# A change to a kernel

A Trainium2 kernel in raw Bass. Each change is traced through the code before it is run; then its result is given, and at the end why.

## The inputs

The reference program's inputs, by name, type and shape:

~~~text
L0_attn_x: float32 [4, 256, 256]
L0_attn_q_kernel: float32 [16, 256, 128]
L0_attn_kv_kernel: float32 [2, 8, 256, 128]
L0_attn_out_kernel: float32 [16, 128, 256]
L0_attn_q_norm_scale: float32 [128]
L0_attn_k_norm_scale: float32 [128]
L0_ffn_w_gate: float32 [256, 1024]
L0_ffn_w_up: float32 [256, 1024]
L0_ffn_w_down: float32 [1024, 256]
L1_attn_W_K: float32 [16, 128, 256]
L1_attn_W_Q: float32 [16, 128, 256]
L1_attn_W_V: float32 [16, 128, 256]
L1_attn_W_O: float32 [256, 2048]
L1_ffn_W1: float32 [1024, 256]
L1_ffn_W2: float32 [256, 1024]
L1_ffn_W3: float32 [1024, 256]
~~~

## The kernel

This version passes the check below. Parts that the changes do not touch are left out, as marked.

~~~python
from contextlib import ExitStack
import concourse.bass as bass
from concourse import mybir
F32 = mybir.dt.float32
F32R = mybir.dt.float32r
BF16 = mybir.dt.bfloat16
ALU = mybir.AluOpType
ACT = mybir.ActivationFunctionType
AX_X = mybir.AxisListType.X
P = 128
D = 256
NC = D // P
TOK = 1024
TILES = TOK // P
DH = 128
PAIRS = 8
UNITS = 8 * PAIRS
HID = 1024
LN_EPS = 1e-5
RMS_EPS = 1e-6
ATTN_SCALE = 0.08838834764831845
ROPE_BASE = 10000.0
LOW = -3.0e38
MASKED = -1.0e30
WA = (1024, 1536)
WA_FFN = 2048
# ... lines 27 to 32 stand in the diff
    return it is not None or 0 <= c < UNITS
def need(eng, sem, it, c, per=1):
    if it is not None:
        eng.wait_ge(sem, it * (LOOP_STEP * per // 1) + c)
    elif c > 0:
        eng.wait_ge(sem, c)
def need_pairs(eng, sem, it, c, per_pair):
    if it is not None:
        eng.wait_ge(sem, it * (2 * per_pair) + c)
    elif c > 0:
        eng.wait_ge(sem, c)
def build(nc, x_in, wa, wax, wb, wdown0, w2t, consts, scales, out):
    with ExitStack() as ctx:
        def sb(name, shape, dt=F32):
            return ctx.enter_context(nc.sbuf_tensor(name, shape, dt))
        def sem(name):
            return ctx.enter_context(nc.semaphore(name))
        bank = [ctx.enter_context(nc.psum_tensor(f"bank{i}", [P, 512], F32)) for i in range(8)]
        S_BANK, PJ_BANK, TQ_BANK, PT_BANK, O_BANK, OP_BANK = 0, 2, 4, 5, 6, 7
# ... lines 52 to 54 left out
        raw_a = sb("raw_a", [P, 2, 1536])
        raw_b = sb("raw_b", [P, 2, WB_FFN])
        a_w = [[sb(f"a_{part}{s}", [P, WA_FFN], F32R) for part in ("hi", "lo")] for s in range(2)]
        b_w = [[sb(f"b_{part}{s}", [P, WB_FFN], F32R) for part in ("hi", "lo")] for s in range(2)]
# ... lines 59 to 64 left out
        rowmax = sb("rowmax", [P, 2, 2])
        negmax = sb("negmax", [P, 2, 2])
        rowsum = sb("rowsum", [P, 4, 2])
        rinv = sb("rinv", [P, 4, 2])
        squares = sb("squares", [P, 384])
        sumsq = sb("sumsq", [P, 2, 3])
        meansq = sb("meansq", [P, 2, 3])
        rms_r = sb("rms_r", [P, TILES, 3])
        rot_a = sb("rot_a", [P, 2, 384])
        rot_b = sb("rot_b", [P, 2, 384])
        cos_t = sb("cos_t", [P, 2, 3, DH])
        sin_t = sb("sin_t", [P, 2, 3, DH])
# ... lines 77 to 85 stand in the diff
        ln_stats = sb("ln_stats", [P, 2, 6])
        ln_mv = sb("ln_mv", [P, TILES, 2])
        ln_ve = sb("ln_ve", [P, TILES])
        ln_r = sb("ln_r", [P, TILES])
        gate = sb("gate", [P, 2, 512])
# ... lines 91 to 103 stand in the diff
                 "proj", "vproj", "qkev", "vev", "sq", "ss", "ms", "rp", "rot", "radd", "roped", "tq", "tqev",
                 "a0hi", "a0", "ahi", "a", "bhi", "b")
        at = [{n: sem(f"L{L}_{n}") for n in names} for L in range(2)]
        raw_as = [[sem(f"L{L}_raw_a{s}") for s in range(2)] for L in range(2)]
        raw_bs = [[sem(f"L{L}_raw_b{s}") for s in range(2)] for L in range(2)]
        fnames = ("whi", "w", "gate", "up", "silu", "h", "abs", "cmp", "hs", "hi", "lo", "down", "xadd")
        ff = [{n: sem(f"F{f}_{n}") for n in fnames} for f in range(2)]
        s_bf, s_w2hi, s_w2lo, s_hadmm, s_hadev = (sem(n) for n in ("butterfly", "w2_hi_made", "w2_lo_made", "had_product", "w2_made"))
        s_out = sem("stored")
        def ffn_pieces(f):
            rest, main = WA_FFN - WA[f], WA[f]
# ... lines 115 to 119 left out
        pieces = [ffn_pieces(f) for f in range(2)]
        def pieces_until(f, last):
            return max(i + 1 for i, p in enumerate(pieces[f]) if p[0] == last)
        def ln_dve_stats(dve, st, t):
            i = 8 * st + t
            nc.vector.bn_stats(ln_stats[:, t % 2, :], x[:, t, :]).then_inc(ln["stats"], 1)
            dve.wait_ge(ln["stats"], i + 1)
            nc.vector.bn_aggr(ln_mv[:, t, :], ln_stats[:, t % 2, :]).then_inc(ln["mv"], 1)
            dve.wait_ge(ln["mv"], i + 1)
            nc.vector.tensor_scalar(ln_ve[:, t:t + 1], ln_mv[:, t, 1:2], LN_EPS, None, ALU.add).then_inc(ln["ve"], 1)
        def ln_pool(pool, st, t):
            i = 8 * st + t
            pool.wait_ge(ln["ve"], i + 1)
            nc.gpsimd.tensor_tensor(ln_r[:, t:t + 1], ln_ve[:, t:t + 1], neg_half[:, 0:1], ALU.pow).then_inc(ln["r"], 1)
        def ln_dve_scale(dve, st, t):
            i = 8 * st + t
            dve.wait_ge(ln["r"], i + 1)
            if i >= 4:
                dve.wait_ge(ln["turned"], i - 3)
            nc.vector.tensor_scalar(xn[:, t % 4, :], x[:, t, :], ln_mv[:, t, 0:1], ln_r[:, t:t + 1],
                                    ALU.subtract, ALU.mult).then_inc(ln["xn"], 1)
        def ln_pe(pe, st, t, bk):
            i = 8 * st + t
            pe.wait_ge(ln["xn"], i + 1)
            for c in range(NC):
                mm = pe.transpose(bank[bk][:, c * P:(c + 1) * P], xn[:, t % 4, c * P:(c + 1) * P], ident)
            mm.then_inc(ln["turned"], 1)
        def ln_act(act, st, t, bk):
            i = 8 * st + t
            act.wait_ge(ln["turned"], i + 1)
            src = bank[bk][:, 0:D].rearrange("p (c t) -> p c t", c=NC)
            nc.scalar.copy(xT[0][:, :, t * P:(t + 1) * P], src).then_inc(ln["hi"], 1)
        def ln_dve_lo(dve, st, t, bk):
            i = 8 * st + t
            dve.wait_ge(ln["hi"], i + 1)
            src = bank[bk][:, 0:D].rearrange("p (c t) -> p c t", c=NC)
            nc.vector.tensor_tensor(xT[1][:, :, t * P:(t + 1) * P], src, xT[0][:, :, t * P:(t + 1) * P].bitcast(F32),
                                    ALU.subtract).then_inc(ln["lo"], 1)
        def pe_slot(pe, L, it, c):
# ... lines 159 to 175 left out
            if live(it, m):
# ... lines 177 to 181 left out
                for i, (h, (l, r)) in enumerate([(h, p) for h in range(2) for p in PASSES]):
                    mm = pe.matmul(bank[OP_BANK][:, 0:D], enc[l][:, h, t * P:(t + 1) * P],
# ... lines 184 to 186 left out
            if live(it, m):
# ... lines 188 to 197 left out
                if L == 0:
                    need(pe, s["rot"], it, m - 1)
                    for i, (g, (l, r)) in enumerate([(g, p) for g in range(NC) for p in PASSES]):
                        mm = pe.matmul(ps[:, :], xT[l][:, g, t * P:(t + 1) * P], a_w[slot][r][:, g * 512:(g + 1) * 512],
                                       start=i == 0, stop=i == 5)
                else:
                    half, w = t // 4, t % 4
                    need(pe, s["qkev"], it, m - 1)
                    for i, (g, (l, r)) in enumerate([(g, p) for g in range(NC) for p in PASSES]):
                        mm = pe.matmul(ps[:, :], a_w[slot][l][:, g * 768 + w * P:g * 768 + (w + 1) * P],
                                       xT[r][:, g, half * 512:(half + 1) * 512], start=i == 0, stop=i == 5)
                mm.then_inc(s["proj"], 1)
            if L == 1:
                m = c + 5
                if live(it, m):
# ... lines 213 to 216 left out
                    for i, (g, (l, r)) in enumerate([(g, p) for g in range(NC) for p in PASSES]):
                        mm = pe.matmul(bank[TQ_BANK][:, 0:D], xT[l][:, g, t * P:(t + 1) * P],
# ... lines 219 to 292 left out
        def dve_slot(dve, L, it, c):
# ... lines 294 to 306 left out
                nc.vector.tensor_tensor(x[:, t, :], bank[OP_BANK][:, 0:D], x[:, t, :], ALU.add).then_inc(s["opadd"], 1)
# ... lines 308 to 313 left out
            if live(it, m):
                w = m % 8
                need(dve, s["ehi"], it, m + 1)
                dst = slice((w // 2) * D, (w // 2 + 1) * D)
# ... lines 318 to 359 left out
        def split(hi, lo, src, eng, s_hi, wait, s_lo):
            nc.gpsimd.tensor_tensor(hi, src, zero[:, 0:1].broadcast_to(list(src.shape)), ALU.add).then_inc(s_hi, 1)
            wait()
            nc.gpsimd.tensor_tensor(lo, src, hi.bitcast(F32), ALU.subtract).then_inc(s_lo, 1)
        def pool_slot(pool, L, it, c):
# ... lines 365 to 380 left out
            if (it is not None or 0 <= m < 64) and m % 2 == 0:
                pair, part = m // 8 + 1, m % 8 // 2
                w, slot = WA[L] // 4, pair % 2
                if part == 0:
# ... lines 385 to 388 left out
                    if L == 1 and it is None and pair == 1:
                        pool.wait_ge(ff[0]["up"], 16)
                cs = slice(part * w, (part + 1) * w)
# ... lines 392 to 395 left out
            if (it is not None or -8 <= m < 56) and m % 2 == 0:
                pair, part = m // 8 + 1, m % 8 // 2
                w, slot = WB // 4, pair % 2
                if part == 0:
                    need_pairs(pool, raw_bs[L][slot], it, 16 * (pair // 2 + 1), 8)
                    need(pool, s["op"], it, 8 * (pair - 1))
                    if L == 1 and it is None and pair == 0:
                        pool.wait_ge(ff[0]["down"], 12)
                    if L == 1 and it is None and pair == 1:
                        pool.wait_ge(ff[0]["down"], 16)
                cs = slice(part * w, (part + 1) * w)
# ... lines 407 to 421 stand in the diff
            base = 16 * f + 8
            for j in range(4):
                i = 4 * k + j
                r = i % 3
                if j == 0:
                    pe.wait_ge(ln["lo"], base + 4 * (th + 1))
                    if k < 2:
                        if k == 0:
                            pe.wait_ge(L["a"], 32)
                        pe.wait_ge(s["w"], pieces_until(f, "x0" if t == 0 else "x1"))
                if i >= 3:
                    pe.wait_ge(s["silu"], i - 2)
                    pe.wait_ge(s["h"], i - 2)
                elif i == 0:
                    pe.wait_ge(L["max"], 2 * UNITS)
                elif i == 1:
# ... lines 438 to 444 stand in the diff
                        c0 = g * HID + up * 512 + j * P
# ... lines 446 to 451 stand in the diff
            for tt in range(4):
                d = 4 * k + tt
                if tt == 0:
                    pe.wait_ge(s["hi"], 4 * k + 4)
# ... lines 456 to 540 stand in the diff
            dve.wait_ge(s["silu"], i + 1)
            dve.wait_ge(s["up"], i + 1)
            if i == 0:
                dve.wait_ge(at[f]["scores"], UNITS)
            if k >= 2:
                dve.wait_ge(s["hi"], 4 * k - 4)
# ... lines 547 to 552 stand in the diff
            dve.wait_ge(s["down"], d + 1)
            nc.vector.tensor_tensor(x[:, t, :], bank[6 + d % 2][:, 0:D], x[:, t, :], ALU.add).then_inc(s["xadd"], 1)
            if f == 0 and k % 2 == 1:
                dve.wait_ge(s["xadd"], d + 1)
# ... lines 557 to 617 stand in the diff
            if ring == "a":
                pool.wait_ge(raw_as[f][slot], 16 * (load // 2 + 1))
                if what == "a9":
                    pool.wait_ge(L["proj"], UNITS)
                    if f == 1:
                        pool.wait_ge(L["vproj"], UNITS)
                source, dst = raw_a[:, slot, src:src + 512], a_w[slot]
            else:
                pool.wait_ge(L["op"], UNITS - 8 * (1 - slot))
                if f == 0:
                    pool.wait_ge(raw_bs[0][slot], 16 * (load // 2 + 1))
                    source = raw_b[:, slot, src:src + 512]
                else:
                    pool.wait_ge(s_hadev, 4)
                    a = 4 * slot + src // D
                    source = w2_a[:, a:a + 2, :].rearrange("p a d -> p (a d)")
                dst = b_w[slot]
# ... lines 635 to 646 stand in the diff
            for j in range(4):
                pool.wait_ge(s["hi"], 4 * k + j + 1)
                pool.wait_ge(s["down"], 4 * k) if k else pool.wait_ge(at[0]["op"], UNITS)
# ... lines 650 to 662 stand in the diff
                    slot = pair % 2
                    if L == 1 and it is None and pair < 2:
                        sp.wait_ge(ff[0]["w"], pieces_until(0, f"x{pair}"))
                        sp.wait_ge(ff[0]["w"], pieces_until(0, f"b{pair}"))
                    if it is None and pair == 2:
                        sp.wait_ge(s["a0"], 1 if L == 0 else 4)
                    else:
                        need_pairs(sp, s["a"], it, 4 * (pair - 2), 4)
                    n = pair if it is None else it * 2 + pair
                    if not (L == 0 and it is None and pair == 0):
                        sp.dma_start(raw_a[:, slot, 0:WA[L]], wa[L][n]).then_inc(raw_as[L][slot], 16)
                    if it is not None or pair < PAIRS:
                        need_pairs(sp, s["b"], it, 4 * (pair - 1), 4)
                        sp.dma_start(raw_b[:, slot, 0:WB], wb[L][n]).then_inc(raw_bs[L][slot], 16)
                for pair in range(4):
                    load(None, pair)
# ... lines 679 to 684 stand in the diff
                sp.wait_ge(s["a"], 32)
                sp.dma_start(raw_a[:, 0, 0:rest], wax[L][0]).then_inc(raw_as[L][0], 16)
                if L == 0:
                    for h in range(2):
                        sp.wait_ge(s["b"], 28 + 4 * h)
                        sp.dma_start(raw_b[:, h, :], wdown0[h]).then_inc(raw_bs[0][h], 16)
                sp.wait_ge(ff[L]["w"], pieces_until(L, "a9"))
                sp.dma_start(raw_a[:, 1, 0:rest], wax[L][1]).then_inc(raw_as[L][1], 16)
            o_v = out.rearrange("(t p) d -> p t d", p=P)
            sp.wait_ge(ff[1]["xadd"], 8)
            sp.dma_start(o_v[:, 0:4, :], x[:, 0:4, :]).then_inc(s_out, 16)
            for t in range(4, 8):
                sp.wait_ge(ff[1]["xadd"], 8 + t + 1)
                sp.dma_start(o_v[:, t, :], x[:, t, :]).then_inc(s_out, 16)
            sp.wait_ge(s_out, 5 * 16)
        @block.gpsimd
        def _(pool):
            nc.gpsimd.memset(zero[:, :], 0.0).then_inc(s_zero, 1)
# ... lines 703 to 831 stand in the diff
    had = np.ones((1, 1), np.float32)
    while had.shape[0] < P:
        had = np.block([[had, had], [had, -had]])
    past, window = i[None, :] <= i[:, None], i[None, :] > i[:, None]
    low = np.float32(MASKED)
    tri = np.where(past, np.float32(0), low)
    win = np.where(window, np.float32(0), low)
    mask0 = np.concatenate([tri, win, tri], 1)
    mask1 = np.concatenate([tri, np.zeros((P, P)), tri], 1)
    frac = np.arange(0, DH, 2, dtype=np.float32) / np.float32(DH)
    timescale = (np.float32(ROPE_BASE) ** frac).astype(np.float32)
    angle = np.arange(2 * P, dtype=np.float32)[:, None] / timescale
# ... lines 844 to 850 stand in the diff
    from concourse.bass_utils import run_bass_kernel_spmd
    a = {n: np.asarray(v) for n, v in inputs.items()}
    def rows(w):
        return w.reshape(NC, P, -1).transpose(1, 0, 2)
    q, kv = a["L0_attn_q_kernel"], a["L0_attn_kv_kernel"]
    pairs0 = [rows(np.concatenate([q[2 * p], q[2 * p + 1], kv[0, p], kv[1, p]], 1)).reshape(P, -1) for p in range(PAIRS)]
    wq, wk, wv = (a[f"L1_attn_W_{n}"].transpose(0, 2, 1) for n in "QKV")
    pairs1 = [rows(np.concatenate([wq[2 * p], wk[2 * p], wq[2 * p + 1], wk[2 * p + 1], wv[2 * p], wv[2 * p + 1]], 1))
# ... lines 859 to 869 left out
    w2t = a["L1_ffn_W2"].T.reshape(8, P, D).transpose(1, 0, 2).reshape(P, -1)
# ... lines 871 to 885 left out
~~~

## The check

Each version is built for the chip and then run in the instruction-level simulator with its race detector on. The run must end, and the outputs must be finite and agree with the reference within bounds. A version can fail by a data race, a semaphore race, a deadlock, NaN or inf, wrong values, a read of memory that it has not written, or a refusal by the build. The simulator fills memory that was never written with NaN and refuses most reads of bytes that still belong to an earlier tile.

## Change 1, to the kernel above

~~~diff
--- before.py
+++ after.py
@@ -27,6 +27,7 @@
 WB = 512
 WB_FFN = 1024
 FIRST_SLOT, LOOP_FROM, LOOP_STEP, LOOPS, LAST_SLOT = -5, 11, 16, 3, 70
+FIRST_TAIL = UNITS - 8 + 7
 HI_HI, HI_LO, LO_HI = (0, 0), (0, 1), (1, 0)
 PASSES = (HI_HI, HI_LO, LO_HI)
 def live(it, c):
@@ -77,9 +78,9 @@
         cst = sb("cst", [P, 1536])
         scl = sb("scl", [P, 4, DH])
         ident = cst[:, 0:128]
-        mask = [cst[:, 256:640], cst[:, 640:1024]]
-        cos_c = cst[:, 1024:1280].rearrange("p (i d) -> p i d", i=2)
-        sin_c = cst[:, 1280:1536].rearrange("p (i d) -> p i d", i=2)
+        mask = [cst[:, 768:1152], cst[:, 1152:1536]]
+        cos_c = cst[:, 256:512].rearrange("p (i d) -> p i d", i=2)
+        sin_c = cst[:, 512:768].rearrange("p (i d) -> p i d", i=2)
         had_r = sb("had_r", [P, P], F32R)
         zero = sb("zero", [P, 1])
         neg_half = sb("neg_half", [P, TILES])
@@ -91,13 +92,14 @@
         hid = qk[:, :, :].rearrange("p (b h) t -> p b (h t)", b=2).rearrange("p b (j t) -> p b j t", j=4)
         mag = v[:, 0, :, :].rearrange("p t d -> p (t d)").rearrange("p (j t) -> p j t", j=4)
         cmp = sb("cmp", [P, 6, 512], BF16)
-        cnt = sb("cnt", [P, 2, 512], BF16)
+        cnt = sb("cnt", [P, 4, 512], BF16)
         encf = [e[:, :, :].rearrange("p h t -> p (h t)").rearrange("p (j t) -> p j t", j=4) for e in enc]
         w2_a = sb("w2_a", [P, 8, D])
         w2_b = v[:, 1, :, :]
         w2_s = [sb("w2_hi", [P, 512], F32R), sb("w2_lo", [P, 512], F32R)]
         s_x = [sem(f"x_loaded{i}") for i in range(4)]
-        s_cst, s_scl, s_w2 = sem("consts_loaded"), sem("scales_loaded"), sem("w2_loaded")
+        s_ident, s_rope, s_mask = sem("identity_loaded"), sem("rotation_loaded"), sem("masks_loaded")
+        s_scl, s_w2 = sem("scales_loaded"), sem("w2_loaded")
         s_zero, s_half, s_tab, s_scq, s_hadr = (sem(n) for n in ("zero_set", "half_set", "tables_made", "qscale_made", "had_copied"))
         ln = {n: sem("ln_" + n) for n in ("stats", "mv", "ve", "r", "xn", "turned", "hi", "lo")}
         names = ("scores", "max", "nb", "exp", "rinv", "pnorm", "pt", "ptev", "pv", "ehi", "elo", "op", "opadd",
@@ -407,15 +409,17 @@
                 done = 4 * pair + part + 1
                 split(b_w[slot][0][:, cs], b_w[slot][1][:, cs], raw_b[:, slot, cs], pool, s["bhi"],
                       lambda: need_pairs(pool, s["bhi"], it, done, 4), s["b"])
-        def slots(eng, L, body, tail):
+        def slots(eng, L, body, head, tail):
             for c in range(FIRST_SLOT, LOOP_FROM):
                 body(eng, L, None, c)
+                if c < FIRST_SLOT + 4:
+                    head(c - FIRST_SLOT + 4)
             with eng.Fori(0, LOOPS) as it:
                 for j in range(LOOP_STEP):
                     body(eng, L, it, LOOP_FROM + j)
             for c in range(LOOP_FROM + LOOP_STEP * LOOPS, LAST_SLOT + 1):
                 body(eng, L, None, c)
-                tail(c)
+                tail(c - FIRST_TAIL)
         def pe_gate_up(pe, f, k):
             s, L = ff[f], at[f]
             th, t = k // 2, k % 2
@@ -438,7 +442,7 @@
                     pe.wait_ge(L["rot" if f == 0 else "qkev"], UNITS)
                 else:
                     pe.wait_ge(L["ptev"], UNITS)
-                    pe.wait_ge(ln["lo"], base + 8)
+                    pe.wait_ge(ln["lo"], base + 4)
                 for up in range(2):
                     ps = bank[2 * r + up]
                     for q, (g, (l, rr)) in enumerate([(g, p) for g in range(NC) for p in PASSES]):
@@ -446,6 +450,15 @@
                         mm = pe.matmul(ps[:, :], a_w[t][l][:, c0:c0 + P], xT[rr][:, g, th * 512:(th + 1) * 512],
                                        start=q == 0, stop=q == 5)
                     mm.then_inc(s["up" if up else "gate"], 1)
+                if k == 0:
+                    for tile in ((4,), (5, 6), (7,), ())[j]:
+                        if tile == 4:
+                            pe.wait_ge(L["elo"], UNITS)
+                        elif tile == 5:
+                            pe.wait_ge(L["opadd"], UNITS)
+                        else:
+                            pe.wait_ge(ln["lo"], base + tile - 1)
+                        ln_pe(pe, 2 * f + 1, tile, 6 + tile % 2)
         def pe_down(pe, f, k):
             s, L = ff[f], at[f]
             t = k % 2
@@ -456,85 +469,118 @@
                     pe.wait_ge(s["lo"], 4 * k + 4)
                     if k < 2:
                         pe.wait_ge(s["w"], pieces_until(f, f"b{t}"))
-                if d == 0:
-                    pe.wait_ge(L["elo"], UNITS)
-                    pe.wait_ge(L["opadd"], UNITS)
+                if d < 2:
+                    pe.wait_ge(ln["lo"], 16 * f + 16)
+                if f == 0 and tt == 0 and k == 2:
+                    pe.wait_ge(s_hadev, 2)
                 if d >= 2:
                     pe.wait_ge(s["xadd"], d - 1)
                 for q, (j, (l, r)) in enumerate([(j, p) for j in range(4) for p in PASSES]):
                     mm = pe.matmul(bank[6 + d % 2][:, 0:D], encf[l][:, j, tt * P:(tt + 1) * P],
                                    b_w[t][r][:, j * D:(j + 1) * D], start=q == 0, stop=q == 11)
                 mm.then_inc(s["down"], 1)
-        def pe_ln(pe, f, th):
-            for t in range(4 * th, 4 * th + 4):
-                pe.wait_ge(ff[f]["xadd"], 8 * (th + 1))
-                pe.wait_ge(ln["lo"], 8 * (2 * f + 2) + t - 1)
-                ln_pe(pe, 2 * f + 2, t, 6 + t % 2)
-        def pe_ffn(pe, f):
-            pe_gate_up(pe, f, 0)
-            pe_gate_up(pe, f, 1)
-            pe_down(pe, f, 0)
-            pe_gate_up(pe, f, 2)
-            pe_down(pe, f, 1)
-            pe_gate_up(pe, f, 3)
-            if f == 0:
-                pe_ln(pe, f, 0)
-                pe.wait_ge(s_hadr, 1)
-                pe.wait_ge(ln["lo"], 16 + 4)
-                for q in range(4):
-                    pe.wait_ge(s_w2lo, q + 1)
-                    if q >= 2:
-                        pe.wait_ge(s_hadev, q - 1)
-                    for r in range(2):
-                        mm = pe.matmul(bank[6 + q % 2][:, :], had_r[:, :], w2_s[r][:, :], start=r == 0, stop=r == 1)
-                    mm.then_inc(s_hadmm, 1)
-                pe.wait_ge(s_hadev, 4)
-            pe_down(pe, f, 2)
-            pe_down(pe, f, 3)
-            if f == 0:
-                pe_ln(pe, f, 1)
+        def pe_hadamard(pe, q):
+            pe.wait_ge(s_w2lo, q + 1)
+            pe.wait_ge(ff[0]["xadd"], (4, 8, 12, 12)[q])
+            if q:
+                pe.wait_ge(s_hadev, q)
+            for r in range(2):
+                mm = pe.matmul(bank[6][:, :], had_r[:, :], w2_s[r][:, :], start=r == 0, stop=r == 1)
+            mm.then_inc(s_hadmm, 1)
+        def pe_ffn0(pe):
+            pe_gate_up(pe, 0, 0)
+            pe_gate_up(pe, 0, 1)
+            pe_gate_up(pe, 0, 2)
+            pe_down(pe, 0, 0)
+            pe_gate_up(pe, 0, 3)
+            pe.wait_ge(s_hadr, 1)
+            pe_hadamard(pe, 0)
+            pe.wait_ge(s_hadev, 1)
+            pe_down(pe, 0, 1)
+            pe_hadamard(pe, 1)
+            pe_down(pe, 0, 2)
+            for t in range(4):
+                pe.wait_ge(ff[0]["xadd"], 12)
+                pe.wait_ge(s_hadev, 2)
+                pe.wait_ge(ln["lo"], 16 + max(t - 1, 0))
+                ln_pe(pe, 2, t, 6 + t % 2)
+            pe.wait_ge(ln["lo"], 20)
+            pe_hadamard(pe, 2)
+            pe_hadamard(pe, 3)
+            pe.wait_ge(s_hadev, 4)
+            pe_down(pe, 0, 3)
+        def pe_ffn1(pe):
+            pe_gate_up(pe, 1, 0)
+            pe_gate_up(pe, 1, 1)
+            pe_down(pe, 1, 0)
+            pe_gate_up(pe, 1, 2)
+            pe_down(pe, 1, 1)
+            pe_gate_up(pe, 1, 3)
+            pe_down(pe, 1, 2)
+            pe_down(pe, 1, 3)
         def act_silu(act, f, i):
             s = ff[f]
             act.wait_ge(s["gate"], i + 1)
             if i >= 2:
                 act.wait_ge(s["h"], i - 1)
             nc.scalar.activation(gate[:, i % 2, :], bank[2 * (i % 3)][:, :], ACT.Silu).then_inc(s["silu"], 1)
-        def act_ffn(act, f):
+        def act_ln_gate(act, f):
+            st = 2 * f + 1
+            ln_act(act, st, 4, 6)
+            act_silu(act, f, 0)
+            ln_act(act, st, 5, 7)
+            ln_act(act, st, 6, 6)
+            act_silu(act, f, 1)
+            ln_act(act, st, 7, 7)
+            act_silu(act, f, 2)
+            act_silu(act, f, 3)
+        def act_hi(act, f, k):
             s = ff[f]
-            act_silu(act, f, 0)
-            act_silu(act, f, 1)
+            if k == 0:
+                act.wait_ge(at[f]["op"], UNITS)
+            else:
+                act.wait_ge(s["down"], 4 * k)
+            for j in range(4):
+                act.wait_ge(s["hs" if f == 0 else "h"], 4 * k + j + 1)
+                nc.scalar.copy(encf[0][:, j, :], hid[:, k % 2, j, :]).then_inc(s["hi"], 1)
+        def act_hadamard(act, q):
+            act.wait_ge(s_hadmm, q + 1)
+            nc.scalar.mul(w2_a[:, 2 * q:2 * q + 2, :].rearrange("p a d -> p (a d)"), bank[6][:, :],
+                          float(HID) ** -0.5).then_inc(s_hadev, 1)
+        def act_ffn0(act):
+            s = ff[0]
+            act_ln_gate(act, 0)
             for k in range(4):
-                act_silu(act, f, 4 * k + 2)
-                act_silu(act, f, 4 * k + 3)
-                if f == 0 and k == 3:
-                    for t in range(4):
-                        ln_act(act, 2, t, 6 + t % 2)
-                    for q in range(4):
-                        act.wait_ge(s_hadmm, q + 1)
-                        nc.scalar.mul(w2_a[:, 2 * q:2 * q + 2, :].rearrange("p a d -> p (a d)"), bank[6 + q % 2][:, :],
-                                      float(HID) ** -0.5).then_inc(s_hadev, 1)
-                if f == 0:
+                if k:
                     for j in range(4):
-                        act.wait_ge(s["h"], 4 * k + j + 1)
-                        if k >= 1:
-                            act.wait_ge(s["cmp"], 6 * k)
-                        elif j == 0:
-                            act.wait_ge(at[0]["pv"], UNITS)
-                        nc.scalar.activation(mag[:, j, :], hid[:, k % 2, j, :], ACT.Abs).then_inc(s["abs"], 1)
+                        act_silu(act, 0, 4 * k + j)
+                if k == 0:
+                    act.wait_ge(at[0]["pv"], UNITS)
+                for j in range(4):
+                    act.wait_ge(s["h"], 4 * k + j + 1)
+                    if k:
+                        act.wait_ge(s["cmp"], 6 * k)
+                    nc.scalar.activation(mag[:, j, :], hid[:, k % 2, j, :], ACT.Abs).then_inc(s["abs"], 1)
+                if k == 3:
+                    act_hadamard(act, 0)
+                if k:
+                    act_hi(act, 0, k - 1)
+            act_hadamard(act, 1)
+            for t in range(4):
+                ln_act(act, 2, t, 6 + t % 2)
+            act_hadamard(act, 2)
+            act_hadamard(act, 3)
+            act_hi(act, 0, 3)
+        def act_ffn1(act):
+            act_ln_gate(act, 1)
+            for k in range(4):
+                if k:
+                    act_silu(act, 1, 4 * k + 2)
+                    act_silu(act, 1, 4 * k + 3)
                 if k < 3:
-                    act_silu(act, f, 4 * k + 4)
-                    act_silu(act, f, 4 * k + 5)
-                for j in range(4):
-                    act.wait_ge(s["hs" if f == 0 else "h"], 4 * k + j + 1)
-                    if j == 0:
-                        if k == 0:
-                            act.wait_ge(at[f]["op"], UNITS)
-                        else:
-                            act.wait_ge(s["down"], 4 * k)
-                    nc.scalar.copy(encf[0][:, j, :], hid[:, k % 2, j, :]).then_inc(s["hi"], 1)
-            if f == 0:
-                for t in range(4, 8):
-                    ln_act(act, 2, t, 6 + t % 2)
+                    act_silu(act, 1, 4 * k + 4)
+                    act_silu(act, 1, 4 * k + 5)
+                act_hi(act, 1, k)
         def dve_hidden(dve, f, i):
             s = ff[f]
             k, j = i // 4, i % 4
@@ -547,6 +593,17 @@
                 dve.wait_ge(s["lo"], 4 * k - 4)
             nc.vector.tensor_tensor(hid[:, k % 2, j, :], bank[2 * (i % 3) + 1][:, :], gate[:, i % 2, :],
                                     ALU.mult).then_inc(s["h"], 1)
+        def dve_ln_hidden(dve, f):
+            st = 2 * f + 1
+            ln_dve_scale(dve, st, 7)
+            ln_dve_lo(dve, st, 4, 6)
+            dve_hidden(dve, f, 0)
+            ln_dve_lo(dve, st, 5, 7)
+            ln_dve_lo(dve, st, 6, 6)
+            dve_hidden(dve, f, 1)
+            ln_dve_lo(dve, st, 7, 7)
+            dve_hidden(dve, f, 2)
+            dve_hidden(dve, f, 3)
         def dve_xadd(dve, f, k, tt):
             s = ff[f]
             d, t = 4 * k + tt, 4 * (k // 2) + tt
@@ -557,61 +614,72 @@
                 ln_dve_stats(dve, 2, t)
         def dve_compare(dve, k, n):
             s = ff[0]
-            a, b = ((0, 1), (0, 2), (0, 3), (1, 2), (1, 3), (2, 3))[n]
+            a, b = ((0, 1), (0, 2), (1, 2), (0, 3), (1, 3), (2, 3))[n]
             dve.wait_ge(s["abs"], 4 * k + b + 1)
             nc.vector.tensor_tensor(cmp[:, n, :], mag[:, a, :], mag[:, b, :], ALU.is_ge).then_inc(s["cmp"], 1)
-        def dve_keep(dve, k, chain):
+        s_cnt = sem("kept_counts")
+        def dve_keep(dve, k, between=()):
             s = ff[0]
-            C01, C02, C03, C12, C13, C23 = range(6)
+            C01, C02, C12, C03, C13, C23 = range(6)
             rules = ((C01, C02, C03, ALU.add, ALU.is_ge, 1.5), (C12, C13, C01, ALU.subtract, ALU.is_ge, 0.5),
                      (C02, C12, C23, ALU.subtract, ALU.is_lt, 0.5), (C03, C13, C23, ALU.add, ALU.is_lt, 1.5))
             dve.wait_ge(s["cmp"], 6 * k + 6)
-            for j, (a, b, c, op, keep, than) in enumerate(rules):
-                nc.vector.tensor_tensor(cnt[:, j % 2, :], cmp[:, a, :], cmp[:, b, :], ALU.add).then_inc(chain, 1)
-                dve.wait_ge(chain, 8 * k + 2 * j + 1)
-                nc.vector.tensor_tensor(cnt[:, j % 2, :], cnt[:, j % 2, :], cmp[:, c, :], op).then_inc(chain, 1)
-                dve.wait_ge(chain, 8 * k + 2 * j + 2)
+            for j, (a, b, _, _, _, _) in enumerate(rules):
+                nc.vector.tensor_tensor(cnt[:, j, :], cmp[:, a, :], cmp[:, b, :], ALU.add).then_inc(s_cnt, 1)
+            for j, (_, _, c, op, _, _) in enumerate(rules):
+                dve.wait_ge(s_cnt, 8 * k + j + 1)
+                nc.vector.tensor_tensor(cnt[:, j, :], cnt[:, j, :], cmp[:, c, :], op).then_inc(s_cnt, 1)
+            for j, (_, _, _, _, keep, than) in enumerate(rules):
+                dve.wait_ge(s_cnt, 8 * k + 4 + j + 1)
                 h = hid[:, k % 2, j, :]
-                nc.vector.scalar_tensor_tensor(out=h, in0=cnt[:, j % 2, :], scalar=than, in1=h, op0=keep,
+                nc.vector.scalar_tensor_tensor(out=h, in0=cnt[:, j, :], scalar=than, in1=h, op0=keep,
                                                op1=ALU.mult).then_inc(s["hs"], 1)
-        s_cnt = sem("kept_counts")
-        def dve_ln_rest(dve, th):
-            for t in range(4 * th, 4 * th + 4):
+                if between and j % 2 == 1:
+                    between[j // 2]()
+        def dve_ffn0(dve):
+            dve_ln_hidden(dve, 0)
+            for k in range(4):
+                if k:
+                    for j in range(4):
+                        dve_hidden(dve, 0, 4 * k + j)
+                for n in range(6):
+                    if k >= 2 and n in (0, 2, 3, 5):
+                        dve_xadd(dve, 0, k - 2, (0, 2, 3, 5).index(n))
+                    dve_compare(dve, k, n)
+                if k < 3:
+                    dve_keep(dve, k)
+            for t in range(4):
                 ln_dve_scale(dve, 2, t)
-            for t in range(4 * th, 4 * th + 4):
+            def two(tt):
+                dve_xadd(dve, 0, 2, tt)
+                dve_xadd(dve, 0, 2, tt + 1)
+            two(0)
+            dve_keep(dve, 3, (lambda: two(2), lambda: None))
+            for t in range(4):
                 ln_dve_lo(dve, 2, t, 6 + t % 2)
-        def dve_ffn(dve, f):
-            s = ff[f]
-            dve_hidden(dve, f, 0)
-            dve_hidden(dve, f, 1)
+            for tt in range(4):
+                dve_xadd(dve, 0, 3, tt)
+                if tt:
+                    ln_dve_scale(dve, 2, 3 + tt)
+            ln_dve_scale(dve, 2, 7)
+        def dve_ffn1(dve):
+            s = ff[1]
+            dve_ln_hidden(dve, 1)
             for k in range(4):
-                dve_hidden(dve, f, 4 * k + 2)
-                dve_hidden(dve, f, 4 * k + 3)
-                if f == 0 and k == 3:
-                    for t in range(4):
-                        ln_dve_lo(dve, 2, t, 6 + t % 2)
-                for n in range(6):
-                    if f == 0:
-                        dve_compare(dve, k, n)
-                    if n >= 2 and k >= 1:
-                        dve_xadd(dve, f, k - 1, n - 2)
-                if f == 0 and k == 2:
-                    for t in range(4):
-                        ln_dve_scale(dve, 2, t)
+                if k:
+                    dve_hidden(dve, 1, 4 * k + 2)
+                    dve_hidden(dve, 1, 4 * k + 3)
+                    for tt in range(4):
+                        dve_xadd(dve, 1, k - 1, tt)
                 if k < 3:
-                    dve_hidden(dve, f, 4 * k + 4)
-                    dve_hidden(dve, f, 4 * k + 5)
-                if f == 0:
-                    dve_keep(dve, k, s_cnt)
-                else:
-                    for j in range(4):
-                        dve.wait_ge(s["hi"], 4 * k + j + 1)
-                        nc.vector.tensor_tensor(encf[1][:, j, :], hid[:, k % 2, j, :], encf[0][:, j, :].bitcast(F32),
-                                                ALU.subtract).then_inc(s["lo"], 1)
+                    dve_hidden(dve, 1, 4 * k + 4)
+                    dve_hidden(dve, 1, 4 * k + 5)
+                for j in range(4):
+                    dve.wait_ge(s["hi"], 4 * k + j + 1)
+                    nc.vector.tensor_tensor(encf[1][:, j, :], hid[:, k % 2, j, :], encf[0][:, j, :].bitcast(F32),
+                                            ALU.subtract).then_inc(s["lo"], 1)
             for tt in range(4):
-                dve_xadd(dve, f, 3, tt)
-            if f == 0:
-                dve_ln_rest(dve, 1)
+                dve_xadd(dve, 1, 3, tt)
         def pool_piece(pool, f, n):
             what, ring, slot, col, src, load = pieces[f][n]
             s, L = ff[f], at[f]
@@ -635,12 +703,12 @@
             split(dst[0][:, col:col + 512], dst[1][:, col:col + 512], source, pool, s["whi"],
                   lambda: pool.wait_ge(s["whi"], n + 1), s["w"])
         def pool_tail(pool, f):
-            def tail(c):
-                n = c - (LOOP_FROM + LOOP_STEP * LOOPS)
+            def tail(t):
+                n = t + FIRST_TAIL - (LOOP_FROM + LOOP_STEP * LOOPS)
                 if n < 5:
                     pool_piece(pool, f, n)
-                if 7 <= c - (UNITS - 8) <= 14:
-                    ln_pool(pool, 2 * f + 1, c - (UNITS - 8) - 7)
+                if t >= 0:
+                    ln_pool(pool, 2 * f + 1, t)
             return tail
         def pool_lo(pool, k):
             s = ff[0]
@@ -650,13 +718,11 @@
                 nc.gpsimd.tensor_tensor(encf[1][:, j, :], hid[:, k % 2, j, :], encf[0][:, j, :].bitcast(F32),
                                         ALU.subtract).then_inc(s["lo"], 1)
         block = ctx.enter_context(nc.Block())
-        last_op = UNITS - 8
         @block.sync
         def _(sp):
             x_v = x_in.rearrange("(t p) d -> p t d", p=P)
             for i in range(4):
                 sp.dma_start(x[:, 2 * i:2 * i + 2, :], x_v[:, 2 * i:2 * i + 2, :]).then_inc(s_x[i], 16)
-            sp.dma_start(w2_a[:, :, :].rearrange("p a d -> p (a d)"), w2t).then_inc(s_w2, 16)
             for L in range(2):
                 s = at[L]
                 def load(it, pair):
@@ -679,6 +745,8 @@
                 with sp.Fori(0, 2) as it:
                     load(it, 4)
                     load(it, 5)
+                if L == 0:
+                    sp.dma_start(w2_a[:, :, :].rearrange("p a d -> p (a d)"), w2t).then_inc(s_w2, 16)
                 load(None, 8)
                 load(None, 9)
                 rest = WA_FFN - WA[L]
@@ -703,129 +771,133 @@
             nc.gpsimd.memset(neg_half[:, :], -0.5).then_inc(s_half, 1)
             pool.wait_ge(s_zero, 1)
             pool.wait_ge(s_half, 1)
-            pool.wait_ge(s_cst, 16)
-            for t in range(TILES):
+            for t in range(4):
                 ln_pool(pool, 0, t)
-                if t == 1:
-                    pool.wait_ge(s_scq, 1)
-                    for tab, c, sc in ((cos_t, cos_c, 0), (sin_t, sin_c, 2)):
-                        for a in range(3):
-                            nc.gpsimd.tensor_tensor(tab[:, :, a, :], c, scl[:, sc + a // 2, :].unsqueeze(1).broadcast_to([P, 2, DH]),
-                                                    ALU.mult).then_inc(s_tab, 1)
+            pool.wait_ge(s_rope, 16)
+            pool.wait_ge(s_scq, 1)
+            for tab, c, sc in ((cos_t, cos_c, 0), (sin_t, sin_c, 2)):
+                for a in range(3):
+                    nc.gpsimd.tensor_tensor(tab[:, :, a, :], c, scl[:, sc + a // 2, :].unsqueeze(1).broadcast_to([P, 2, DH]),
+                                            ALU.mult).then_inc(s_tab, 1)
+            for t in range(4, TILES):
+                ln_pool(pool, 0, t)
+            slots(pool, 0, pool_slot, lambda t: None, pool_tail(pool, 0))
+            for n in range(5, len(pieces[0])):
+                pool_piece(pool, 0, n)
+            pool.wait_ge(s_ident, 16)
             nc.gpsimd.tensor_tensor(had_r[:, :], cst[:, 128:256], zero[:, 0:1].broadcast_to([P, P]), ALU.add).then_inc(s_hadr, 1)
-            for L in range(2):
-                slots(pool, L, pool_slot, pool_tail(pool, L))
-                for n in range(5, len(pieces[L])):
-                    pool_piece(pool, L, n)
-                if L == 1:
-                    break
-                pool_lo(pool, 0)
-                pool.wait_ge(s_w2, 16)
-                src, dst, n = w2_a[:, :, :], w2_b, 0
-                for h in (4, 2, 1):
-                    a = src.rearrange("p (g s h) d -> p g s (h d)", s=2, h=h)
-                    b = dst.rearrange("p (g s h) d -> p g s (h d)", s=2, h=h)
-                    nc.gpsimd.tensor_tensor(b[:, :, 0, :], a[:, :, 0, :], a[:, :, 1, :], ALU.add).then_inc(s_bf, 1)
-                    nc.gpsimd.tensor_tensor(b[:, :, 1, :], a[:, :, 0, :], a[:, :, 1, :], ALU.subtract).then_inc(s_bf, 1)
-                    n += 2
-                    pool.wait_ge(s_bf, n)
-                    src, dst = dst, src
-                pool_lo(pool, 1)
-                for q in range(4):
-                    if q == 0:
-                        for t in range(4):
-                            ln_pool(pool, 2, t)
-                    if q == 1:
-                        pool_lo(pool, 2)
-                    if q:
-                        pool.wait_ge(s_hadmm, q)
-                    split(w2_s[0][:, :], w2_s[1][:, :], src[:, 2 * q:2 * q + 2, :].rearrange("p a d -> p (a d)"), pool, s_w2hi,
-                          lambda: pool.wait_ge(s_w2hi, q + 1), s_w2lo)
-                pool.wait_ge(raw_as[1][0], 16)
-                pool.wait_ge(ff[0]["up"], 12)
-                w = WA[1] // 4
-                for part in range(4):
-                    cs = slice(part * w, (part + 1) * w)
-                    if part == 3:
-                        pool_lo(pool, 3)
-                    split(a_w[0][0][:, cs], a_w[0][1][:, cs], raw_a[:, 0, cs], pool, at[1]["a0hi"],
-                          lambda: pool.wait_ge(at[1]["a0hi"], part + 1), at[1]["a0"])
-                for t in range(4, 8):
-                    ln_pool(pool, 2, t)
+            pool_lo(pool, 0)
+            pool.wait_ge(s_w2, 16)
+            src, dst, n = w2_a[:, :, :], w2_b, 0
+            for h in (4, 2, 1):
+                a = src.rearrange("p (g s h) d -> p g s (h d)", s=2, h=h)
+                b = dst.rearrange("p (g s h) d -> p g s (h d)", s=2, h=h)
+                nc.gpsimd.tensor_tensor(b[:, :, 0, :], a[:, :, 0, :], a[:, :, 1, :], ALU.add).then_inc(s_bf, 1)
+                nc.gpsimd.tensor_tensor(b[:, :, 1, :], a[:, :, 0, :], a[:, :, 1, :], ALU.subtract).then_inc(s_bf, 1)
+                n += 2
+                pool.wait_ge(s_bf, n)
+                src, dst = dst, src
+            def w2_part(q):
+                if q:
+                    pool.wait_ge(s_hadmm, q)
+                split(w2_s[0][:, :], w2_s[1][:, :], src[:, 2 * q:2 * q + 2, :].rearrange("p a d -> p (a d)"), pool, s_w2hi,
+                      lambda: pool.wait_ge(s_w2hi, q + 1), s_w2lo)
+            w2_part(0)
+            pool_lo(pool, 1)
+            pool.wait_ge(raw_as[1][0], 16)
+            pool.wait_ge(ff[0]["up"], 12)
+            w = WA[1] // 4
+            for part in range(4):
+                cs = slice(part * w, (part + 1) * w)
+                split(a_w[0][0][:, cs], a_w[0][1][:, cs], raw_a[:, 0, cs], pool, at[1]["a0hi"],
+                      lambda: pool.wait_ge(at[1]["a0hi"], part + 1), at[1]["a0"])
+            pool_lo(pool, 2)
+            for t in range(4):
+                ln_pool(pool, 2, t)
+            w2_part(1)
+            w2_part(2)
+            pool_lo(pool, 3)
+            w2_part(3)
+            for t in range(4, 8):
+                ln_pool(pool, 2, t)
+            slots(pool, 1, pool_slot, lambda t: None, pool_tail(pool, 1))
+            for n in range(5, len(pieces[1])):
+                pool_piece(pool, 1, n)
         @block.scalar
         def _(act):
+            act.dma_start(cst[:, 0:256], consts[:, 0:256]).then_inc(s_ident, 16)
             act.dma_start(raw_a[:, 0, 0:WA[0]], wa[0][0]).then_inc(raw_as[0][0], 16)
-            act.dma_start(cst[:, :], consts).then_inc(s_cst, 16)
             act.dma_start(scl[:, :, :], scales).then_inc(s_scl, 16)
+            act.dma_start(cst[:, 256:768], consts[:, 256:768]).then_inc(s_rope, 16)
+            act.dma_start(cst[:, 768:1536], consts[:, 768:1536]).then_inc(s_mask, 16)
             act.wait_ge(raw_as[0][0], 16)
             nc.scalar.copy(a_w[0][0][:, 0:WA[0]], raw_a[:, 0, 0:WA[0]]).then_inc(at[0]["a0hi"], 1)
-            for t in range(TILES):
-                ln_act(act, 0, t, 4 + t % 2)
+            for t in range(4):
+                ln_act(act, 0, t, 4 + t)
             for L in range(2):
-                def tail(c):
-                    t = c - last_op - 9
-                    if 0 <= t < 8:
-                        if t == 0:
+                def tail(t):
+                    if 2 <= t < 6:
+                        if t == 2:
                             act.wait_ge(at[L]["proj"], UNITS)
                             if L == 1:
                                 act.wait_ge(at[L]["vproj"], UNITS)
-                        ln_act(act, 2 * L + 1, t, 4)
-                slots(act, L, act_slot, tail)
-                tail(LAST_SLOT + 1)
-                tail(LAST_SLOT + 2)
-                act_ffn(act, L)
+                        ln_act(act, 2 * L + 1, t - 2, TQ_BANK)
+                slots(act, L, act_slot, lambda t: ln_act(act, 2 * L, t, 6 + t % 2), tail)
+                (act_ffn0, act_ffn1)[L](act)
         @block.vector
         def _(dve):
-            dve.wait_ge(s_scl, 16)
-            for n, i in enumerate((0, 2)):
-                ins = nc.vector.tensor_scalar(scl[:, i, :], scl[:, i, :], ATTN_SCALE, None, ALU.mult)
-            ins.then_inc(s_scq, 1)
+            for t in range(4):
+                dve.wait_ge(s_x[t // 2], 16)
+                ln_dve_stats(dve, 0, t)
+            for t in range(4):
+                ln_dve_scale(dve, 0, t)
             dve.wait_ge(at[0]["a0hi"], 1)
             nc.vector.tensor_tensor(a_w[0][1][:, 0:WA[0]], raw_a[:, 0, 0:WA[0]], a_w[0][0][:, 0:WA[0]].bitcast(F32),
                                     ALU.subtract).then_inc(at[0]["a0"], 1)
-            for t in range(TILES + 2):
-                if t < TILES:
-                    dve.wait_ge(s_x[t // 2], 16)
-                    ln_dve_stats(dve, 0, t)
-                if 1 <= t <= TILES:
-                    ln_dve_scale(dve, 0, t - 1)
-                if 2 <= t:
-                    ln_dve_lo(dve, 0, t - 2, 4 + t % 2)
+            dve.wait_ge(s_scl, 16)
+            nc.vector.tensor_scalar(scl[:, 0::2, :], scl[:, 0::2, :], ATTN_SCALE, None, ALU.mult).then_inc(s_scq, 1)
+            for t in range(4):
+                ln_dve_lo(dve, 0, t, 4 + t)
+            for t in range(4, TILES):
+                dve.wait_ge(s_x[t // 2], 16)
+                ln_dve_stats(dve, 0, t)
+            for t in range(4, TILES):
+                ln_dve_scale(dve, 0, t)
             dve.wait_ge(s_tab, 6)
+            dve.wait_ge(s_mask, 16)
             for L in range(2):
-                def tail(c):
-                    t = c - last_op - 7
-                    if 0 <= t < 8:
-                        dve.wait_ge(at[L]["opadd"], last_op + t + 1)
+                def tail(t):
+                    if 0 <= t:
+                        dve.wait_ge(at[L]["opadd"], UNITS - 8 + t + 1)
                         ln_dve_stats(dve, 2 * L + 1, t)
-                    if 0 <= t - 1 < 8:
+                    if 1 <= t:
                         ln_dve_scale(dve, 2 * L + 1, t - 1)
-                    if 0 <= t - 2 < 8:
-                        ln_dve_lo(dve, 2 * L + 1, t - 2, 4)
-                slots(dve, L, dve_slot, tail)
-                tail(LAST_SLOT + 1)
-                tail(LAST_SLOT + 2)
-                dve_ffn(dve, L)
+                    if 2 <= t < 6:
+                        ln_dve_lo(dve, 2 * L + 1, t - 2, TQ_BANK)
+                slots(dve, L, dve_slot, lambda t: ln_dve_lo(dve, 2 * L, t, 6 + t % 2), tail)
+                (dve_ffn0, dve_ffn1)[L](dve)
         @block.tensor
         def _(pe):
-            pe.wait_ge(s_cst, 16)
-            for t in range(TILES):
-                if t >= 2:
-                    pe.wait_ge(ln["lo"], t - 1)
-                ln_pe(pe, 0, t, 4 + t % 2)
-            pe.wait_ge(ln["lo"], TILES)
+            pe.wait_ge(s_ident, 16)
+            for t in range(4):
+                ln_pe(pe, 0, t, 4 + t)
             for L in range(2):
-                def tail(c):
-                    t = c - last_op - 8
-                    if 0 <= t < 8:
-                        if t == 0:
+                def head(t):
+                    if L == 0:
+                        pe.wait_ge(ln["lo"], t - 1)
+                    else:
+                        pe.wait_ge(ff[0]["xadd"], 16)
+                        pe.wait_ge(ln["lo"], 16 + t - 1)
+                    ln_pe(pe, 2 * L, t, 6 + t % 2)
+                def tail(t):
+                    if 1 <= t < 5:
+                        if t == 1:
                             pe.wait_ge(at[L]["tqev" if L == 0 else "vev"], UNITS)
                         else:
-                            pe.wait_ge(ln["lo"], 8 * (2 * L + 1) + t)
-                        ln_pe(pe, 2 * L + 1, t, 4)
-                slots(pe, L, pe_slot, tail)
-                tail(LAST_SLOT + 1)
-                pe_ffn(pe, L)
+                            pe.wait_ge(ln["lo"], 8 * (2 * L + 1) + t - 1)
+                        ln_pe(pe, 2 * L + 1, t - 1, TQ_BANK)
+                slots(pe, L, pe_slot, head, tail)
+                (pe_ffn0, pe_ffn1)[L](pe)
 def shape_constants(np):
     i = np.arange(P)
     ident = np.eye(P, dtype=np.float32)
@@ -844,7 +916,7 @@
     cos, sin = np.cos(angle.astype(np.float64)), np.sin(angle.astype(np.float64))
     cos = np.concatenate([cos, cos], 1).reshape(2, P, DH).transpose(1, 0, 2).reshape(P, 2 * DH)
     sin = np.concatenate([-sin, sin], 1).reshape(2, P, DH).transpose(1, 0, 2).reshape(P, 2 * DH)
-    return np.concatenate([ident, had, mask0, mask1, cos, sin], 1).astype(np.float32)
+    return np.concatenate([ident, had, cos, sin, mask0, mask1], 1).astype(np.float32)
 def kernel(**inputs):
     import numpy as np
     import concourse.bacc as bacc
~~~

### Trace

1. Hunks in order.
- Constant `FIRST_TAIL = 64 - 8 + 7 = 63`.
- `cst` columns reordered: rotation tables at 256:768, masks at 768:1536.
- `cnt` goes from 2 to 4 slots of 512 bf16. `s_cst` becomes `s_ident`, `s_rope` and `s_mask`.
- `slots` gains `head` for the first four slots, and `tail` gets `c - 63`.
- `pe_gate_up`: the i == 2 wait drops to `base + 4`, and k == 0 now turns tiles 4 to 7 into banks 6 and 7.
- `pe_down` start waits change. The Hadamard product uses bank 6 only and is spread between the downs. The FFN is split into `_ffn0` and `_ffn1` on PE, ACT and DVE.
- Compare order and `dve_keep` are rewritten.
- The w2 load moves after the SP loop. Pool's middle section is reordered. Prologues and tails are rewritten on all engines, and the host concatenation is changed.

2. Constants. The host now gives `[ident, had, cos, sin, mask0, mask1]`, that is 128, 128, 256, 256, 384, 384 columns. The views are 256:512, 512:768, 768:1152 and 1152:1536, so they agree. Three DMAs write 0:256, 256:768 and 768:1536. PE waits `s_ident`, Pool waits `s_rope` before the tables and `s_ident` before `had_r`, and DVE waits `s_mask` before its slots. Every byte is ordered before its reader.

3. Prologue. Tiles 0 to 3 go to banks 4 to 7. `head` runs for c = -5..-2 with t = 4..7 and waits `ln["lo"] >= t - 1`. Tile 4 in bank 6 needs tile 2's lo, count 3, which is the wait. Tile 7 in bank 7 needs tile 5's, count 6, also the wait. DVE makes `s_scq` before it needs Pool's r for tiles 4 to 7, so Pool's table block does not close a cycle. The exact xT wait of projection lies in left-out lines.

4. Tails. PE tail t = 1..4 (c = 64..67) turns tiles 0..3 into bank 4; t = 2 waits lo 9 in layer 0, which is tile 0's. ACT and DVE handle these at t = 2..5. DVE scales tile 6 at t = 7 and tile 7 in `dve_ln_hidden`, where i = 15 waits turned 12, tile 3. No tile is dropped. With bank 4 used only up to tile 3, `base + 4` = 12 is the right count for gate piece 2.

5. Tiles 4 to 7 inside gate_up(0). Tile 4 enters bank 6 after `elo` 64, tile 5 enters bank 7 after `opadd` 64. Tile 6 waits lo base + 5 = 13, tile 4's count, and tile 7 waits 14, tile 5's. ACT runs hi 4, silu 0, hi 5, hi 6, silu 1, hi 7; DVE runs lo 4, hidden 0, lo 5, lo 6, hidden 1, lo 7. gate_up piece 3 needs silu 1 and h 1 only. This moves forward.

6. ffn0, k = 0 to 2. PE does gate_up 0, 1, 2 before down(0). Piece i = 11 needs silu 9 and h 9; h 9 is hidden 8, which needs hi 4 and lo 4. ACT gives hi(0) during its k = 1, with `op` 64 and hs 4, and Pool gives `pool_lo(0)`. down(0) needs lo 4, and its d = 2 needs xadd 1, which DVE issues before compare 0 of k = 2. ACT's hi(1) waits down 4, which PE reaches without gate_up(3). Is there a ring here? None.

7. First Hadamard products. Pool runs `w2_part(0)`, then `pool_lo(1)`, which waits hi 8 and down 4. gate_up(3) needs hidden 12, hence hi 8 and lo 8, both available. PE's `pe_hadamard(pe, 0)` waits w2lo 1 and xadd 4; ACT evacuates it in k = 3 after the four abs, then does hi(2), which waits down 8. PE waits hadev 1 and runs down(1); DVE's xadds sit before the compares of k = 3. Pool's `pool_lo(2)` then gets hi 12 and down 8, ln_pool for tiles 0 to 3 follows, and `w2_part(1)` waits hadmm 1. Product 1 waits w2lo 2, xadd 8, hadev 1; ACT's `act_hadamard(act, 1)` follows hi(2). This also moves.

8. down(2) and the turned tiles. down(2) waits hadev 2 and lo 12. DVE scales four tiles, then xadds 9 and 10, half of keep(3), xadds 11 and 12. PE then turns tiles 0 to 3 with xadd 12 and lo 16, 16, 17, 18. ACT copies them, DVE subtracts after keep(3), PE gets lo 20. Meanwhile Pool has run `w2_part(2)`, gated on hadmm 2, so w2lo is 3. Product 2 runs, hadmm becomes 3, and ACT's `act_hadamard(act, 2)` makes hadev 3.

9. Does the last product finish? PE is now in `pe_hadamard(pe, 3)`, whose first line is `pe.wait_ge(s_w2lo, q + 1)`, so s_w2lo >= 4. The fourth increment comes only from `w2_part(3)`. On Pool the order is:
 `w2_part(2)`, `pool_lo(pool, 3)`, `w2_part(3)`.
`pool_lo(pool, 3)` begins with `pool.wait_ge(s["hi"], 4 * k + j + 1)`, 13 for j = 0. The hi semaphore of layer 0 is incremented only in `act_hi`; calls for k = 0, 1, 2 give 12. The thirteenth needs `act_hi(act, 0, 3)`.

10. On ACT the order is `act_hadamard(act, 2)`, `act_hadamard(act, 3)`, `act_hi(act, 0, 3)`. `act_hadamard(act, 3)` waits `s_hadmm` 4, incremented only by PE's product 3. So Pool waits hi 13, which stands behind ACT's wait for hadmm 4, which needs PE's product 3, which waits w2lo 4, which stands behind Pool's wait. Could another engine break it? DVE's keep(3) supplies hs 16 and down(2) supplies down 12, but those serve `act_hi`, not the wait in front of it. Pool's other w2 parts give only 3. The removed code placed `pool_lo(pool, 3)` after all four w2 parts, so this ring is new. The waits sit in each engine's own instruction stream, and the Trainium skill (Architecture page) states that engines run their own streams and meet only through semaphores; nothing lets ACT take its copy ahead of the mul.

11. Remaining places, briefly. `dve_keep` runs four adds, four second operations (add or subtract) each gated by `8 * k + j + 1`, then the products by `8 * k + 4 + j + 1`. Are these counts met by the right increments? VectorE increments arrive in queue order, as the Trainium skill (PSUM page) calls that queue strict FIFO, so the j-th count belongs to the j-th add. The new compare order matches the renamed indices C12 = 2, C03 = 3. The w2 load writes `w2_a` once before Pool's `s_w2` wait. `w2_b`, a half of `v`, is written after `pool_lo(0)` has waited `op` 64. pe_ffn1 would not be reached.

12. Weighing. No earlier race was found in the printed lines: banks 6 and 7 change hands with lo, xadd, hadev, `elo` or `opadd` waits. The ring of steps 9 and 10 does not depend on timing; every schedule arrives there with hi = 12, w2lo = 3, hadmm = 3. The forecast is that the run stops in layer 0's FFN with PE, ACT and Pool waiting on each other, the rest of DVE and SP behind them.

Verdict before the run: it deadlocks (chance of passing: 3 in 100).

### Result

The version deadlocked.

~~~text
DeadlockException: Deadlock detected!
simulate(): machine quiescent with 14 timeline(s) still parked — deadlock:
  Core 0: PL waits for ACT, ACT waits for PE, PE waits for PL.
  The program has branches, so an instruction said to be still to come may never run.
  Core 0: PL is stuck at I-821 (EventSemaphore, just before kernel.py:718): F0_hi (Sem203) is 12 and must be >= 13. ACT I-1842 (TensorCopy, kernel.py:545) would add 1, but comes 2 instructions after I-1839, where ACT is stuck; 3 more instructions would add to it.
  Core 0: ACT is stuck at I-1839 (Activation, kernel.py:
~~~

## Trying a fix

Steps 9 and 10 found this ring. The message shows PL at F0_hi 12, needing 13, and ACT stuck two instructions before its copy; the ACT line is cut. Pool must make `w2_part(3)`, which needs only product 2, before `pool_lo(pool, 3)`, as the removed order did.

~~~diff
--- before.py
+++ after.py
@@ -817,6 +817,6 @@
             w2_part(1)
             w2_part(2)
+            w2_part(3)
             pool_lo(pool, 3)
-            w2_part(3)
             for t in range(4, 8):
                 ln_pool(pool, 2, t)
~~~

`w2_part(3)` waits only for `s_hadmm` 3, which product 2 gives. Then `s_w2lo` 4 frees product 3, ACT's last mul, `act_hi(act, 0, 3)`, Pool's low parts and down(3). Reading `ffn0` to its end and all of `ffn1` gives no further ring. The risk is layer 1, never reached so far: its projection of tiles 4 to 7 likely rests on `ln["lo"]` waits in left-out lines, as in layer 0. Passing is more likely than not. Chance of passing: 82 in 100.

The patched version passed the check.

The run confirms that the swap opens the ring and that layer 1, not reached before, passes too; the patched version was not run on a chip. The patch cures the fault. It gives up nothing that could have run: with ACT's order as it stands, the low parts of k = 3 can never come before `w2_part(3)`. Putting `act_hi(act, 0, 3)` before `act_hadamard(act, 3)` is another place, untested. The forecast's layer 1 risk was a guess at left-out lines.

## Why change 1 failed

The deciding rule, from the code, is that no wait may stand ahead of the work that feeds it round a ring. Before the change, Pool made all four w2 parts before its low parts of k = 3. The version was not run on a chip, but it would hang there too: the Trainium skill's page on debugging hangs names unsatisfiable semaphore waits as a cause.

The trace in hindsight. The forecast was right, and steps 9 and 10 decided it. Step 10's remark on the removed code holds: `pool_lo` for k = 3 stood at part 3 of the later `a_w` split, after all four w2 parts. Step 3 leaves the projection's wait to left-out lines, and step 11 rests the order of the `cnt` increments on a strict FIFO queue. The failing run settles the ring. The patched version's pass agrees with steps 2 to 8 and 11 in the simulator; it settles nothing about the chip. No second fault showed.

To carry over. When work on several engines is reordered, write out each engine's order for the last round and follow every wait to the instruction that feeds it, checking that this instruction does not stand behind a wait that leads back to the start.
